# A change to a kernel

A Trainium2 kernel in raw Bass. Each change is traced through the code before it is run; then its result is given, and at the end why.

## The inputs

From the reference program:

~~~python
kernel_name = 'mk_perceiver_d1_seqx_r4_7c4dc3'
~~~

The reference program's inputs, by name, type and shape:

~~~text
x: float32 [1, 128, 256]
ctx_1024: float32 [1, 12544, 256]
L0_xattn_Wq: float32 [256, 256]
L0_xattn_bq: float32 [256]
L0_xattn_Wk: float32 [256, 256]
L0_xattn_bk: float32 [256]
L0_xattn_Wv: float32 [256, 256]
L0_xattn_bv: float32 [256]
L0_attn_w_ln1: float32 [256]
L0_attn_w_ln2: float32 [256]
L0_attn_W_qkvz: float32 [256, 3072]
L0_attn_W_ba: float32 [256, 16]
L0_attn_conv_w: float32 [2048, 4]
L0_attn_dt_bias: float32 [8]
L0_attn_A_log: float32 [8]
L0_attn_gate_norm_w: float32 [128]
L0_attn_W_out: float32 [1024, 256]
L0_attn_W_router: float32 [256, 8]
L0_attn_W_gate_e: float32 [8, 256, 128]
L0_attn_W_up_e: float32 [8, 256, 128]
L0_attn_W_down_e: float32 [8, 128, 256]
L0_ffn_rw1: float32 [256, 1024]
L0_ffn_rb1: float32 [1024]
L0_ffn_rw2: float32 [1024, 8]
L0_ffn_rb2: float32 [8]
L0_ffn_W1: float32 [8, 256, 1024]
L0_ffn_b1: float32 [8, 1024]
L0_ffn_W2: float32 [8, 1024, 256]
L0_ffn_b2: float32 [8, 256]
~~~

## The kernel

This version passes the check below. Parts that the changes do not touch are left out, as marked.

~~~python
from contextlib import ExitStack
import concourse.bass as bass
from concourse import mybir
P = 128
T = 128
D = 256
DC = D // P
S = 12544
GT = 7
NG = S // P // GT
RING = 4
GK = GT * P
HALF = GK // 2
NC = DC * GT
HK, HV = 4, 8
KEY, VAL = HK * P, HV * P
CONV = 2 * KEY + VAL
NCH = CONV // P
E = 8
FF = 1024
FC = FF // P
SLOTS = 4
LEVELS = 7
CHANNELS = (1, 0, 2, 3)
V_LEVEL = 3
CTX_BANKS = (0, 1, 7, 0)
LN_EPS, RMS_EPS = 1e-5, 1e-6
NORM = 1.0 / 16.0
# ... lines 29 to 31 left out
ALU = mybir.AluOpType
ACT = mybir.ActivationFunctionType
AX = mybir.AxisListType.X
def columns(sizes):
    at, out = 0, {}
    for name, n in sizes:
        out[name] = (at, at + n)
        at += n
    return out, at
EARLY, EARLY_N = columns([
# ... lines 42 to 47 left out
EARLY_CUTS = (0, EARLY["wq"][0], EARLY["wv"][0], EARLY_N)
LATE, LATE_USED = columns([
    ("qkvz", DC * (CONV + VAL)), ("ba", DC * 2 * HV), ("out", HV * D), ("gate", DC * E * P),
    ("up", DC * E * P), ("down", E * D), ("router", DC * E), ("rw1", DC * FF), ("rw2", FC * E)])
EXPERT_N = DC * FF + FC * D
LATE_PARTS = NG - RING
EARLY_SLOTS = 2
PART_N = -(-(LATE_USED + EARLY_SLOTS * EXPERT_N) // LATE_PARTS)
LATE_N = PART_N * LATE_PARTS
assert NG * GK == S
def perceiver(nc, early, late, experts, ctx, bv, b2, out):
    with ExitStack() as stack:
        def sb(name, cols, dt=F32, rows=P):
            return stack.enter_context(nc.sbuf_tensor(name, [rows, cols], dt))
        def sem(name):
            return stack.enter_context(nc.semaphore(name))
        E_sb = sb("early_sb", EARLY_N)
        W_sb = sb("late_sb", LATE_N)
        R1 = sb("ring", RING * GT * D)
        def parts(overlay, name, cols):
            return [overlay.enter_context(nc.sbuf_tensor(f"{name}_{part}", [P, cols], F32R)) for part in ("hi", "lo")]
# ... lines 69 to 71 left out
        with ExitStack() as overlay:
            ctxT = parts(overlay, "ctxT", NC * P)
            G = parts(overlay, "G", D)
            PT = parts(overlay, "probsT", GK)
# ... lines 76 to 80 left out
        psum = stack.enter_context(nc.psum_tensor("psum", [P, 8, 512], F32))
        bank = [psum[:, i, :] for i in range(8)]
        def early_at(name):
            a, b = EARLY[name]
            return E_sb[:, a:b]
        def late_at(name, **kw):
            a, b = LATE[name]
            return W_sb[:, a:b].rearrange("p (c n) -> p c n", **kw)
# ... lines 89 to 107 left out
        rw1 = late_at("rw1", c=DC)
# ... lines 109 to 116 left out
        AW = R1[:, 0:2048].rearrange("p (h a t) -> p h a t", h=HV, a=2)
        DT = R1[:, 2048:3072].rearrange("p (h t) -> p h t", h=HV)
        gstrict = R1[:, 3072:4096].rearrange("p (h t) -> p h t", h=HV)
        X = R1[:, 4096:5120].rearrange("p (h t) -> p h t", h=HV)
        Y = R1[:, 5120:6144].rearrange("p (h t) -> p h t", h=HV)
        Bv = R1[:, 6144:7168].rearrange("p (h t) -> p h t", h=HV)
        qkvT = R2[:, 0:2048].rearrange("p (c t) -> p c t", c=NCH)
        squares = R2[:, 2048:3072].rearrange("p (c t) -> p c t", c=2 * HK)
# ... lines 125 to 127 left out
        core = R2[:, 7168:8192].rearrange("p (h t) -> p h t", h=HV)
# ... lines 129 to 134 left out
        relT = R2[:, 0:1024].rearrange("p (c t) -> p c t", c=FC)
        hT = [R2[:, 4096 + 1024 * i:5120 + 1024 * i].rearrange("p (c t) -> p c t", c=FC) for i in range(2)]
        xn = sb("xn", D)
        xT = sb("xT", D)
        QT = R2[:, 6784:7040]
        OT = R2[:, 7040:7296]
        scratch = R2[:, 7680:7936]
        hh = sb("hh", D)
        O = sb("O", D)
# ... lines 144 to 154 left out
        def s_(name, a=0, b=None):
            lo, hi = smalls[name]
            return sm[:, lo + a:(hi if b is None else lo + b)]
        names = """early_in early3_in rows_in late_in out_done
            consts_set eps_set
            early2_in dve_chain act_chain pool_chain conv_v steps_zeroed y_free credit mx_done dm_done l_done exp_tab m_done y_ident cleared
            ln_var ln_sd ln_xn ln_T ln_xT q_ready q_done g_ready g_done qb_done bv_ready
            ctx_transposed ctxT_hi ctxT_lo ctx_hi ctx_lo probsT_hi scores_ready max_ready exp_done alpha_done probs_transposed probsT_lo pv_done acc_done
            o_T o_copied att_ready
            var1_done sd1_done xz_done xz_T xz_copied ba_done ba_read softplus_in u_ready eau_done ln1p_done g_done2 gs_done
            proj_bank tap0_done conv_done silu_done z_done zs_done
            beta_done sq_done n2_done n2_read kn_in kn_done decay_done dt_done gram_done aw_done vT_done bv_done
            y_init x_T x_init t_mm t_done xy_mm xy_done delta_mm delta_done o_mm osq_done ms_done f_sd f_done core_done core_done2 zo_done raw_v core_T coreT_done
            out_mm h_done hsq_done hsd_done x2_done x2_T x2_copied lg_mm th_in th_done route_done gu_mm gact_done prod_done prod_T prodT_done
            moe_mm x3_done ln3_sd xf_done xf_T xf_copied r1_mm rel_done sc_mm sc_in sc_th gate_done gate_T gateT_done b2_mm acc_init
            h_mm hT_done hT2_done y_mm y_added h0_done""".split()
        s = {n: sem(n) for n in names}
        ctx_in = [sem(f"ctx_in{r}") for r in range(RING)]
        slot_in = [sem(f"slot_in{r}") for r in range(SLOTS)]
        block = stack.enter_context(nc.Block())
        @block.sync
        def _(sp):
            def early_part(i, done):
                at = slice(EARLY_CUTS[i], EARLY_CUTS[i + 1])
                sp.dma_start(E_sb[:, at], early[:, at]).then_inc(s[done], 16)
            early_part(0, "early_in")
            early_part(1, "early2_in")
            sp.dma_start(bv_sb[:, :], bv).then_inc(s["rows_in"], 16)
            sp.dma_start(b2_sb[:, :], b2).then_inc(s["rows_in"], 16)
            ctx_g = ctx.rearrange("(p g t) d -> p g (t d)", p=P, g=NG)
            R1g = R1[:, :].rearrange("p (r n) -> p r n", r=RING)
            def group(g, r):
                sp.dma_start(R1g[:, r, :], ctx_g[:, g, :]).then_inc(ctx_in[r], 16)
            def part(i):
                sp.dma_start(W_sb[:, bass.ts(i, PART_N)], late[i, :, :]).then_inc(s["late_in"], 16)
            group(0, 0)
            early_part(2, "early3_in")
            for r in range(1, RING):
                group(r, r)
            with sp.Fori(0, 2) as i:
                for r in range(RING):
                    part(i * RING + r)
                    sp.wait_ge(s["ctx_lo"], i * RING + (r + 1))
                    group(i * RING + (RING + r), r)
            for r in range(2):
                part(2 * RING + r)
                sp.wait_ge(s["ctx_lo"], 2 * RING + r + 1)
                group(3 * RING + r, r)
            sp.wait_ge(s["pv_done"], NG)
            for j in range(EARLY_SLOTS, SLOTS):
                sp.dma_start(slots[j], experts[j - EARLY_SLOTS, :, :]).then_inc(slot_in[j], 16)
            for j in range(SLOTS):
                sp.wait_ge(s["y_mm"], j + 3)
                sp.dma_start(slots[j], experts[SLOTS - EARLY_SLOTS + j, :, :]).then_inc(slot_in[j], 16)
            sp.wait_ge(s["m_done"], 1)
            sp.dma_start(out, O[:, :]).then_inc(s["out_done"], 16)
            sp.wait_ge(s["out_done"], 16)
        @block.gpsimd
        def _(pool):
            nc.gpsimd.memset(s_("eps", 0, 1), LN_EPS).then_inc(s["eps_set"], 1)
            nc.gpsimd.memset(s_("eps", 1, 2), LN_EPS * RMS_EPS).then_inc(s["eps_set"], 1)
            nc.gpsimd.memset(s_("eps", 2, 3), RMS_EPS).then_inc(s["eps_set"], 1)
            nc.gpsimd.memset(s_("eps", 3, 4), 1.0).then_inc(s["eps_set"], 1)
            nc.gpsimd.memset(sixteenth[:, :], NORM).then_inc(s["consts_set"], 1)
            nc.gpsimd.memset(O[:, :], 0.0).then_inc(s["consts_set"], 1)
            nc.gpsimd.memset(s_("l"), 0.0).then_inc(s["consts_set"], 1)
            nc.gpsimd.memset(s_("M", 0, 1), -3e38).then_inc(s["consts_set"], 1)
            def ctx_lo_parts(g, r):
                pool.wait_ge(s["ctx_hi"], g + 1)
                nc.gpsimd.tensor_tensor(ctxNv[1][:, r % 2], ring[:, r], ctxNv[0][:, r % 2], ALU.subtract).then_inc(s["ctx_lo"], 1)
            with pool.Fori(0, 3) as i:
                for j in range(RING):
                    ctx_lo_parts(i * RING + j, j)
            for g in range(3 * RING, NG):
                ctx_lo_parts(g, g % RING)
            pool.wait_ge(s["pv_done"], NG)
            pool.wait_ge(s["early_in"], 16)
            nc.gpsimd.tensor_copy(Y, ident.rearrange("p (a t) -> p a t", a=1).to_broadcast([P, HV, P])).then_inc(s["y_ident"], 1)
            for i in range(2):
                nc.gpsimd.memset(steps[i], 0.0).then_inc(s["steps_zeroed"], 1)
            for b in range(2):
                pool.wait_ge(s["raw_v"], b + 1)
                chunks = slice(2 * HK + 4 * b, 2 * HK + 4 * b + 4)
                for d in range(4):
                    w = conv_w[:, chunks, 3 - d:4 - d].to_broadcast([P, 4, T - d])
                    product = qkvT[:, chunks, :] if d == 0 else tap[:, 4 * b:4 * b + 4, d:T]
                    nc.gpsimd.tensor_tensor(product, rawv[:, 4 * b:4 * b + 4, 0:T - d], w, ALU.mult).then_inc(s["pool_chain"], 1)
                    pool.wait_ge(s["pool_chain"], 6 * b + max(1, 2 * d))
                    if d > 0:
                        nc.gpsimd.tensor_tensor(qkvT[:, chunks, d:T], qkvT[:, chunks, d:T], product, ALU.add)\
                            .then_inc(s["conv_v" if d == 3 else "pool_chain"], 1)
                        pool.wait_ge(s["conv_v"] if d == 3 else s["pool_chain"], b + 1 if d == 3 else 6 * b + 2 * d + 1)
            for lv in range(3, LEVELS):
                pool.wait_ge(s["xy_mm"], 2 * (lv - 2))
                nc.gpsimd.memset(steps[lv % 2], 0.0).then_inc(s["steps_zeroed"], 1)
        @block.tensor
        def _(pe):
            def transposes(pairs, done):
                for o, i in pairs:
                    last = nc.tensor.transpose(o, i, ident)
                last.then_inc(done, 1)
            def wide(o, lhs, rhs, n=DC):
                for c in range(n):
                    last = nc.tensor.matmul(o, lhs(c), rhs(c), start=(c == 0), stop=(c == n - 1))
                return last
            def half(t, c):
                return t[:, c * P:(c + 1) * P]
            def ctx_transposes(g, r, quads):
                for q in quads:
                    if q == 3:
                        pe.wait_ge(s["ctxT_lo"], g * 4 + 1)
                    blocks = range(4 * q, min(4 * q + 4, NC))
                    transposes([(bank[CTX_BANKS[q]][:, (b % 4) * P:(b % 4 + 1) * P],
                                 ring[:, r, b % GT, (b // GT) * P:(b // GT + 1) * P]) for b in blocks],
                               s["ctx_transposed"])
            pe.wait_ge(s["early_in"], 16)
# ... lines 271 to 274 left out
            pe.wait_ge(s["consts_set"], 4)
            nc.tensor.matmul(bank[3][:, 0:D], sixteenth[:, :], bv_sb[:, :], start=True, stop=True).then_inc(s["bv_ready"], 1)
            pe.wait_ge(s["ln_xT"], 1)
            for m in range(DC):
# ... lines 279 to 285 left out
            a = EARLY["bk"][0]
            wide(bank[6][:, D:D + 1], lambda c: half(QT, c), lambda c: E_sb[:, a + c:a + c + 1]).then_inc(s["g_ready"], 1)
            def scores(g, first=False):
                if not first:
                    pe.wait_ge(s["exp_done"], g)
                for hf in range(2):
                    pe.wait_ge(s["ctxT_lo"], g * 4 + (3 + hf))
                    terms = [(a, b, c) for a, b in ((0, 0), (1, 0), (0, 1)) for c in range(DC)]
                    for i, (a, b, c) in enumerate(terms):
                        last = nc.tensor.matmul(bank[2 + hf][:, 0:HALF], G[a][:, c * P:(c + 1) * P],
                                                ctxTv[b][:, c, hf * HALF:(hf + 1) * HALF], start=(i == 0), stop=(i == len(terms) - 1))
                last.then_inc(s["scores_ready"], 1)
            def probs_transposes(g, first=False):
                pe.wait_ge(s["exp_done"], g + 1)
                if not first:
                    pe.wait_ge(s["probsT_lo"], g * 2)
                for q, tiles in ((0, range(0, 4)), (1, range(4, 7))):
                    transposes([(bank[4 + q][:, (t % 4) * P:(t % 4 + 1) * P], probs[:, t * P:(t + 1) * P]) for t in tiles],
                               s["probs_transposed"])
            def attend(g, r, first=False):
                if not first:
                    pe.wait_ge(s["acc_done"], g + 1)
# ... lines 308 to 344 left out
            pe.wait_ge(s["xz_copied"], 1)
            wide(bank[7][:, 0:2 * HV], lambda c: half(xT, c), lambda c: w_ba[:, c, :]).then_inc(s["ba_done"], 1)
            def project(i):
                for k in range(4):
                    n = 4 * CHANNELS[i] + k
                    last = wide(bank[1 + i][:, k * P:(k + 1) * P], lambda c: w_qkvz[:, c, n * P:(n + 1) * P], lambda c: half(xT, c))
                last.then_inc(s["proj_bank"], 1)
            def project_z(b):
                wide(bank[5 + b][:, :], lambda c: half(xT, c),
                     lambda c: w_qkvz[:, c, CONV + 512 * b:CONV + 512 * (b + 1)]).then_inc(s["z_done"], 1)
            project(0)
            project(1)
# ... lines 357 to 368 left out
            pe.wait_ge(s["sq_done"], 1)
            def lengths(first):
                for c in range(first, first + HK):
                    last = nc.tensor.matmul(bank[0][:, c:c + 1], squares[:, c, :], ones[:, 0:1], start=True, stop=True)
                last.then_inc(s["n2_done"], 1)
            def gram(k, other):
                o = bank[1 + k // 2][:, (k % 2) * 256 + other * P:(k % 2) * 256 + (other + 1) * P]
                return nc.tensor.matmul(o, qkvT[:, HK + k, :], qkvT[:, HK + k if other == 0 else k, :], start=True, stop=True)
# ... lines 377 to 390 left out
            project_z(0)
            pe.wait_ge(s["raw_v"], 2)
            for b in range(2):
                pe.wait_ge(s["y_init"], b + 1)
                transposes([(bank[3 + b][:, k * P:(k + 1) * P], Y[:, 4 * b + k, :]) for k in range(4)], s["x_T"])
                if b == 0:
                    project_z(1)
            pe.wait_ge(s["n2_read"], 1)
            for lv in range(1, LEVELS):
                bs = 2 ** lv
                for b in range(2):
                    if lv == 1:
                        pe.wait_ge(s["x_init"], b + 1)
                    else:
                        pe.wait_ge(s["xy_done"], 2 * (lv - 2) + b + 1)
                    for k in range(4):
                        h = 4 * b + k
                        last = nc.tensor.matmul(bank[0 if b == 0 else 7][:, k * 64:(k + 1) * 64].rearrange("p (n w) -> p n w", w=bs),
                                                AW[:, h, 0, :], X[:, h, :].rearrange("p (n z w) -> p n z w", z=2, w=bs)[:, :, 0, :],
                                                start=True, stop=True)
                    last.then_inc(s["t_mm"], 1)
                for b in range(2):
                    pe.wait_ge(s["t_done"], 2 * (lv - 1) + b + 1)
                    st = steps[lv % 2]
                    for k in range(4):
                        h = 4 * b + k
                        if lv < LEVELS - 1:
                            nc.tensor.matmul(bank[1 + b][:, k * 64:(k + 1) * 64].rearrange("p (n w) -> p n w", w=bs),
                                             Y[:, h, :], st[:, h, :].rearrange("p (n z w) -> p n z w", z=2, w=bs)[:, :, 0, :],
                                             start=True, stop=True)
                        last = nc.tensor.matmul(bank[1 + b][:, 256 + k * 64:256 + (k + 1) * 64].rearrange("p (n w) -> p n w", w=bs),
                                                st[:, h, :], Y[:, h, :].rearrange("p (n z w) -> p n z w", z=2, w=bs)[:, :, 1, :],
                                                start=True, stop=True)
                    last.then_inc(s["xy_mm"], 1)
                if lv == V_LEVEL:
                    pe.wait_ge(s["zs_done"], 2)
                    pe.wait_ge(s["silu_done"], 4)
                    for b in range(2):
                        transposes([(bank[5 + b][:, k * P:(k + 1) * P], qkvT[:, 2 * HK + 4 * b + k, :]) for k in range(4)], s["vT_done"])
            for b in range(2):
                pe.wait_ge(s["xy_done"], 2 * (LEVELS - 2) + b + 1)
                pe.wait_ge(s["bv_done"], 2)
                for k in range(4):
                    last = nc.tensor.matmul(bank[3 + b][:, k * P:(k + 1) * P], Y[:, 4 * b + k, :], Bv[:, 4 * b + k, :], start=True, stop=True)
                last.then_inc(s["delta_mm"], 1)
            for b in range(2):
                pe.wait_ge(s["delta_done"], b + 1)
                for k in range(4):
                    last = nc.tensor.matmul(bank[5 + b][:, k * P:(k + 1) * P], AW[:, 4 * b + k, 1, :], delta[:, 4 * b + k, :], start=True, stop=True)
                last.then_inc(s["o_mm"], 1)
            for b in range(2):
                pe.wait_ge(s["core_done"], b + 1)
                pe.wait_ge(s["core_done2"], b + 1)
                transposes([(bank[3 + b][:, k * P:(k + 1) * P], core[:, 4 * b + k, :]) for k in range(4)], s["core_T"])
            for h in range(HV):
                if h % 4 == 0:
                    pe.wait_ge(s["coreT_done"], h // 4 + 1)
                last = nc.tensor.matmul(bank[0][:, 0:D], coreT[:, h, :], w_out[:, h, :], start=(h == 0), stop=(h == HV - 1))
            last.then_inc(s["out_mm"], 1)
            pe.wait_ge(s["h_done"], 1)
            transposes([(half(bank[1], c), half(hh, c)) for c in range(DC)], s["x2_T"])
            pe.wait_ge(s["x2_copied"], 1)
            wide(bank[1][:, D:D + E], lambda c: half(xT, c), lambda c: w_router[:, c, :]).then_inc(s["lg_mm"], 1)
            def gate_up(b, o, w):
                wide(bank[o + b][:, :], lambda c: half(xT, c), lambda c: w[:, c, 512 * b:512 * (b + 1)]).then_inc(s["gu_mm"], 1)
            def products(b):
                pe.wait_ge(s["prod_done"], 4 * b + 4)
                transposes([(bank[3 + b][:, k * P:(k + 1) * P], prod[:, 4 * b + k, :]) for k in range(4)], s["prod_T"])
            def downs(b):
                pe.wait_ge(s["prodT_done"], b + 1)
                for e in range(4 * b, 4 * b + 4):
                    last = nc.tensor.matmul(bank[0][:, 0:D], prodT[:, e, :], w_down[:, e, :], start=(e == 0), stop=(e == E - 1))
                return last
# ... lines 464 to 466 left out
            products(0)
            gate_up(1, 5, w_up)
            downs(0)
            products(1)
            last = downs(1)
            last.then_inc(s["moe_mm"], 1)
            pe.wait_ge(s["xf_done"], 1)
            transposes([(half(bank[1], c), half(xn, c)) for c in range(DC)], s["xf_T"])
            pe.wait_ge(s["xf_copied"], 1)
            for b in range(2):
                for k in range(4):
                    n = 4 * b + k
                    last = wide(bank[3 + b][:, k * P:(k + 1) * P], lambda c: rw1[:, c, n * P:(n + 1) * P], lambda c: half(xT, c))
                last.then_inc(s["r1_mm"], 1)
            for n in range(FC):
                if n % 4 == 0:
                    pe.wait_ge(s["rel_done"], n + 4)
                last = nc.tensor.matmul(bank[0][:, D:D + E], relT[:, n, :], rw2[:, n, :], start=(n == 0), stop=(n == FC - 1))
            last.then_inc(s["sc_mm"], 1)
            with pe.Fori(0, E // SLOTS) as i:
                for j in range(SLOTS):
                    w1 = slots[j][:, 0:DC * FF].rearrange("p (c n) -> p c n", c=DC)
                    w2 = slots[j][:, DC * FF:EXPERT_N].rearrange("p (c n) -> p c n", c=FC)
                    pe.wait_ge(slot_in[j], i * 16 + (1 if j < EARLY_SLOTS else 16))
                    for b in range(2):
                        for k in range(4):
# ... lines 493 to 502 left out
                    last.then_inc(s["y_mm"], 1)
            pe.wait_ge(s["gate_done"], 1)
            nc.tensor.transpose(bank[7][0:E, 0:P], s_("gate"), ident).then_inc(s["gate_T"], 1)
            pe.wait_ge(s["gateT_done"], 1)
            nc.tensor.matmul(bank[0][:, 0:D], gateT[:, :], b2_sb[:, :], start=True, stop=True).then_inc(s["b2_mm"], 1)
        @block.scalar
        def _(act):
            chain = [0]
            def link(ins):
                chain[0] += 1
                ins.then_inc(s["act_chain"], 1)
                act.wait_ge(s["act_chain"], chain[0])
# ... lines 515 to 518 left out
            act.wait_ge(s["ln_var"], 1)
            nc.scalar.activation(s_("sd", 0, 1), s_("mv", 1, 2), ACT.Sqrt, bias=s_("eps", 0, 1)).then_inc(s["ln_sd"], 1)
            nc.scalar.activation(s_("negA"), early_at("A_log"), ACT.Exp).then_inc(s["exp_tab"], 1)
            act.wait_ge(s["q_ready"], 1)
            a = EARLY["bq"][0]
            for m in range(DC):
                nc.scalar.activation(QT[:, m * P:(m + 1) * P], bank[5][:, m * P:(m + 1) * P], ACT.Identity,
                                     bias=E_sb[:, a + m:a + m + 1]).then_inc(s["q_done"], 1)
            def hi_parts(g, quads, first=False):
                if not first:
                    act.wait_ge(s["scores_ready"], g)
                for q in quads:
                    act.wait_ge(s["ctx_transposed"], g * 4 + (q + 1))
                    n = min(512, NC * P - 512 * q)
                    nc.scalar.activation(ctxT[0][:, 512 * q:512 * q + n], bank[CTX_BANKS[q]][:, 0:n], ACT.Copy).then_inc(s["ctxT_hi"], 1)
            def exps(g, b, first=False):
                act.wait_ge(s["max_ready"], g + 1)
                if not first:
                    act.wait_ge(s["probs_transposed"], g * 2)
                    act.wait_ge(s["acc_done"], g)
                nc.scalar.activation(probs[:, :].rearrange("p (z k) -> p z k", z=2), psum[:, 2:4, 0:HALF], ACT.Exp,
                                     bias=s_("nb"), accum_out=s_("rowsum", b, b + 1)).then_inc(s["exp_done"], 1)
                nc.scalar.activation(s_("al", b, b + 1), s_("dm", b, b + 1), ACT.Exp).then_inc(s["alpha_done"], 1)
            def ctx_hi_parts(g, r, first=False):
                if not first:
                    act.wait_ge(s["pv_done"], g - 1)
                nc.scalar.activation(ctxNv[0][:, r % 2], ring[:, r], ACT.Copy).then_inc(s["ctx_hi"], 1)
            def probs_hi_parts(g, first=False):
                if not first:
                    act.wait_ge(s["pv_done"], g)
                for q, tiles in ((0, 4), (1, 3)):
                    act.wait_ge(s["probs_transposed"], g * 2 + (q + 1))
                    nc.scalar.activation(probsT[0][:, 4 * q:4 * q + tiles, :], bank[4 + q][:, 0:tiles * P].rearrange("p (t q) -> p t q", q=T),
                                         ACT.Copy).then_inc(s["probsT_hi"], 1)
# ... lines 553 to 571 left out
            act.wait_ge(s["var1_done"], 1)
            nc.scalar.activation(s_("sd", 0, 1), s_("mv", 1, 2), ACT.Sqrt, bias=s_("eps", 0, 1)).then_inc(s["sd1_done"], 1)
            nc.scalar.activation(s_("sd", 1, 2), s_("mv", 1, 2), ACT.Sqrt, bias=s_("eps", 1, 2), scale=1.0 + RMS_EPS).then_inc(s["sd1_done"], 1)
            link(nc.scalar.activation(s_("spare", 1, 2), s_("eps", 3, 4), ACT.Exp))
            act.wait_ge(s["u_ready"], 1)
            link(nc.scalar.activation(s_("au"), s_("u"), ACT.Abs))
            link(nc.scalar.activation(s_("sp"), s_("au"), ACT.Exp, scale=-1.0))
            nc.scalar.activation(s_("au"), s_("sp"), ACT.Ln, bias=s_("eps", 3, 4)).then_inc(s["ln1p_done"], 1)
            for i in range(2):
                act.wait_ge(s["proj_bank"], i + 1)
# ... lines 582 to 589 left out
            for i in range(2):
# ... lines 591 to 593 left out
                act.wait_ge(s["silu_done"], i + 1)
                nc.scalar.activation(squares[:, at, :], qkvT[:, at, :], ACT.Square).then_inc(s["sq_done"], 1)
                if i == 0:
                    nc.scalar.activation(s_("beta"), s_("ba", 0, HV), ACT.Tanh, scale=0.5).then_inc(s["beta_done"], 1)
                act.wait_ge(s["proj_bank"], 3 + i)
                nc.scalar.activation(rawv[:, 4 * i:4 * i + 4, :], bank[3 + i][:, :].rearrange("p (h t) -> p h t", h=4), ACT.Copy).then_inc(s["raw_v"], 1)
            for b in range(2):
                act.wait_ge(s["x_T"], b + 1)
                nc.scalar.activation(X[:, 4 * b:4 * b + 4, :], bank[3 + b][:, :].rearrange("p (h t) -> p h t", h=4), ACT.Copy).then_inc(s["x_init"], 1)
            for b in range(2):
                act.wait_ge(s["z_done"], b + 1)
# ... lines 605 to 611 left out
            for b in range(2):
                act.wait_ge(s["vT_done"], b + 1)
                for k in range(4):
                    h = 4 * b + k
                    last = nc.scalar.activation(Bv[:, h, :], bank[5 + b][:, k * P:(k + 1) * P], ACT.Copy, scale=s_("kn", h // 2, h // 2 + 1))
                last.then_inc(s["bv_done"], 1)
            for b in range(2):
                act.wait_ge(s["delta_mm"], b + 1)
                nc.scalar.activation(delta[:, 4 * b:4 * b + 4, :], bank[3 + b][:, :].rearrange("p (h t) -> p h t", h=4), ACT.Copy).then_inc(s["delta_done"], 1)
            for b in range(2):
                act.wait_ge(s["o_mm"], b + 1)
                nc.scalar.activation(squares[:, 4 * b:4 * b + 4, :], bank[5 + b][:, :].rearrange("p (h t) -> p h t", h=4), ACT.Square).then_inc(s["osq_done"], 1)
            for b in range(2):
                act.wait_ge(s["ms_done"], b + 1)
                nc.scalar.activation(s_("f", 4 * b, 4 * b + 4), s_("ms", 4 * b, 4 * b + 4), ACT.Sqrt).then_inc(s["f_sd"], 1)
            for b in range(2):
                act.wait_ge(s["f_done"], b + 1)
                for k in (2, 3):
                    h = 4 * b + k
                    last = nc.scalar.activation(core[:, h, :], core[:, h, :], ACT.Copy, scale=s_("f", h, h + 1))
                last.then_inc(s["core_done2"], 1)
            for b in range(2):
                act.wait_ge(s["core_T"], b + 1)
                nc.scalar.activation(coreT[:, 4 * b:4 * b + 4, :], bank[3 + b][:, :].rearrange("p (h t) -> p h t", h=4), ACT.Copy,
                                     scale=early_at("gate_norm")).then_inc(s["coreT_done"], 1)
            act.wait_ge(s["h_done"], 1)
            link(nc.scalar.activation(scratch[:, :], hh[:, :], ACT.Square, accum_out=s_("sd", 0, 1)))
            nc.scalar.activation(s_("sd", 1, 2), s_("sd", 0, 1), ACT.Sqrt, scale=1.0 / D, bias=s_("eps", 2, 3)).then_inc(s["hsd_done"], 1)
            act.wait_ge(s["th_in"], 1)
            nc.scalar.activation(s_("th"), s_("dm", 0, 1), ACT.Tanh, scale=0.5).then_inc(s["th_done"], 1)
            for b in range(2):
                act.wait_ge(s["x2_done"], 1)
                act.wait_ge(s["gu_mm"], 2 * b + 1)
                nc.scalar.activation(gact[:, 4 * b:4 * b + 4, :], bank[3 + b][:, :].rearrange("p (h t) -> p h t", h=4), ACT.Silu,
                                     scale=s_("rs", 0, 1)).then_inc(s["gact_done"], 1)
            for b in range(2):
                act.wait_ge(s["prod_T"], b + 1)
                nc.scalar.activation(prodT[:, 4 * b:4 * b + 4, :], bank[3 + b][:, :].rearrange("p (h t) -> p h t", h=4), ACT.Copy).then_inc(s["prodT_done"], 1)
            act.wait_ge(s["x3_done"], 1)
            nc.scalar.activation(s_("sd", 0, 1), s_("mv", 1, 2), ACT.Sqrt, bias=s_("eps", 0, 1)).then_inc(s["ln3_sd"], 1)
            act.wait_ge(s["sc_in"], 1)
            nc.scalar.activation(s_("th"), s_("dm", 0, 1), ACT.Tanh, scale=0.5).then_inc(s["sc_th"], 1)
            a = EARLY["b1"][0]
            with act.Fori(0, E // SLOTS) as i:
                for j in range(SLOTS):
                    act.wait_ge(s["h_mm"], i * 8 + (2 * j + 1))
                    act.wait_ge(s["y_mm"], i * SLOTS + (j + 1))
                    for k in range(4):
                        last = nc.scalar.activation(hT[j % 2][:, k, :], bank[3 + 2 * (j % 2)][:, k * P:(k + 1) * P], ACT.Relu,
                                                    bias=E_sb[:, bass.ds(i * (SLOTS * FC) + (a + j * FC + k), 1)])
                    last.then_inc(s["hT_done"], 1)
            act.wait_ge(s["gate_T"], 1)
            nc.scalar.activation(gateT[:, :], bank[7][0:E, 0:P], ACT.Copy).then_inc(s["gateT_done"], 1)
        @block.vector
        def _(dve):
            V = nc.vector
            chain = [0]
            def link(ins):
                chain[0] += 1
                ins.then_inc(s["dve_chain"], 1)
                dve.wait_ge(s["dve_chain"], chain[0])
            def moments(t):
                link(V.bn_stats(s_("stats"), t))
                return V.bn_aggr(s_("mv"), s_("stats"))
            def lo_parts(g, quads):
                for q in quads:
                    dve.wait_ge(s["ctxT_hi"], g * 4 + (q + 1))
                    n = min(512, NC * P - 512 * q)
                    at = slice(512 * q, 512 * q + n)
                    V.tensor_tensor(ctxT[1][:, at], bank[CTX_BANKS[q]][:, 0:n], ctxT[0][:, at], ALU.subtract).then_inc(s["ctxT_lo"], 1)
            V.memset(s_("dummy", 0, 1), 0.0).then_inc(s["y_free"], 2)
            V.memset(s_("dummy", 1, 2), 0.0).then_inc(s["y_mm"], 2)
# ... lines 684 to 689 left out
            link(V.reciprocal(s_("rs", 0, 1), s_("sd", 0, 1)))
            V.tensor_scalar(xn[:, :], x, s_("mv", 0, 1), s_("rs", 0, 1), ALU.subtract, ALU.mult).then_inc(s["ln_xn"], 1)
            V.tensor_scalar(s_("w1p"), early_at("w_ln1"), 1.0, None, ALU.add).then_inc(s["dve_chain"], 1)
            V.tensor_scalar(s_("w2p"), early_at("w_ln2"), 1.0, None, ALU.add).then_inc(s["dve_chain"], 1)
            chain[0] += 2
            dve.wait_ge(s["ln_T"], 1)
            V.tensor_copy(xT[:, :], bank[4][:, 0:D]).then_inc(s["ln_xT"], 1)
            dve.wait_ge(s["bv_ready"], 1)
            V.tensor_tensor(xb[:, :], bank[3][:, 0:D], x, ALU.add).then_inc(s["g_done"], 1)
            lo_parts(0, range(2))
            dve.wait_ge(s["g_ready"], 1)
            V.tensor_copy(s_("qb"), bank[6][:, D:D + 1]).then_inc(s["g_done"], 1)
            link(V.tensor_copy(G[0][:, :], bank[6][:, 0:D]))
            V.tensor_tensor(G[1][:, :], bank[6][:, 0:D], G[0][:, :], ALU.subtract).then_inc(s["g_done"], 1)
            dve.wait_ge(s["g_done"], 3)
            dve.wait_ge(s["consts_set"], 4)
            def maxima(g, b):
                dve.wait_ge(s["scores_ready"], g + 1)
                V.tensor_reduce(s_("mx"), psum[:, 2:4, 0:HALF], mybir.AxisListType.XY, ALU.max).then_inc(s["mx_done"], 1)
                dve.wait_ge(s["mx_done"], g * 2 + 1)
                V.tensor_scalar(s_("M", 1 - b, 2 - b), s_("mx"), s_("qb"), s_("M", b, b + 1), ALU.add, ALU.max).then_inc(s["mx_done"], 1)
                dve.wait_ge(s["mx_done"], g * 2 + 2)
                V.tensor_tensor(s_("dm", b, b + 1), s_("M", b, b + 1), s_("M", 1 - b, 2 - b), ALU.subtract).then_inc(s["dm_done"], 1)
                V.tensor_tensor(s_("nb"), s_("qb"), s_("M", 1 - b, 2 - b), ALU.subtract).then_inc(s["max_ready"], 1)
            def accumulate(g, b):
                dve.wait_ge(s["pv_done"], g + 1)
                dve.wait_ge(s["acc_done"], g + 1)
                V.scalar_tensor_tensor(O[:, :], O[:, :], s_("al", b, b + 1), bank[6][:, 0:D], ALU.mult, ALU.add).then_inc(s["acc_done"], 1)
            def sums(g, b):
                dve.wait_ge(s["exp_done"], g + 1)
                dve.wait_ge(s["alpha_done"], g + 1)
                dve.wait_ge(s["l_done"], g)
                V.scalar_tensor_tensor(s_("l"), s_("l"), s_("al", b, b + 1), s_("rowsum", b, b + 1), ALU.mult, ALU.add).then_inc(s["l_done"], 1)
            def probs_lo_parts(g):
                for q, tiles in ((0, 4), (1, 3)):
                    dve.wait_ge(s["probsT_hi"], g * 2 + (q + 1))
                    V.tensor_tensor(probsT[1][:, 4 * q:4 * q + tiles, :], bank[4 + q][:, 0:tiles * P].rearrange("p (t q) -> p t q", q=T),
                                    probsT[0][:, 4 * q:4 * q + tiles, :], ALU.subtract).then_inc(s["probsT_lo"], 1)
# ... lines 728 to 777 left out
            def taps(i):
                dve.wait_ge(s["tap0_done"], i + 1)
                for d in (1, 2, 3):
                    for k in range(4):
                        n = 4 * CHANNELS[i] + k
                        last = V.scalar_tensor_tensor(qkvT[:, n, d:T], bank[1 + i][:, k * P:(k + 1) * P - d], conv_w[:, n, 3 - d:4 - d],
                                                      qkvT[:, n, d:T], ALU.mult, ALU.add)
                        last.then_inc(s["conv_done" if d == 3 and k == 3 else "dve_chain"], 1)
                    chain[0] += 4 if d < 3 else 3
                    dve.wait_ge(s["dve_chain"], chain[0])
# ... lines 788 to 799 left out
            for b in range(2):
# ... lines 801 to 813 left out
                yo = Y[:, 4 * b:4 * b + 4, :].rearrange("p h (n z) -> p h n z", z=2)[:, :, :, 1]
                V.tensor_tensor(yo, yo, tmp, ALU.add).then_inc(s["y_init"], 1)
            dve.wait_ge(s["n2_done"], 2)
            V.tensor_scalar(s_("eq"), bank[0][:, 0:HK], P * RMS_EPS, P * RMS_EPS * RMS_EPS, ALU.mult, ALU.add).then_inc(s["n2_read"], 1)
            dve.wait_ge(s["n2_read"], 1)
            dve.wait_ge(s["y_init"], 2)
            dve.wait_ge(s["x_init"], 2)
            for lv in range(1, LEVELS):
                bs = 2 ** lv
                st = steps[lv % 2]
                def first(t, b, z):
                    return t[:, 4 * b:4 * b + 4, :].rearrange("p h (n z w) -> p h n z w", z=2, w=bs)[:, :, :, z, :]
                def four(t):
                    return t.rearrange("p (h n w) -> p h n w", h=4, w=bs)
                for b in range(2):
                    dve.wait_ge(s["t_mm"], 2 * (lv - 1) + b + 1)
                    dve.wait_ge(s["steps_zeroed"], max(2, lv))
                    m = masks[:, lv - 1:lv, :].to_broadcast([P, 4, 64]).rearrange("p h (n w) -> p h n w", w=bs)
                    V.tensor_tensor(first(st, b, 0), four(bank[0 if b == 0 else 7][:, 0:256]), m, ALU.mult).then_inc(s["t_done"], 1)
                for b in range(2):
                    dve.wait_ge(s["xy_mm"], 2 * (lv - 1) + b + 1)
                    if lv < LEVELS - 1:
                        link(V.tensor_tensor(first(X, b, 0), first(X, b, 0), four(bank[1 + b][:, 0:256]), ALU.subtract))
                    V.tensor_tensor(first(Y, b, 1), first(Y, b, 1), four(bank[1 + b][:, 256:512]), ALU.subtract).then_inc(s["xy_done"], 1)
                dve.wait_ge(s["xy_done"], 2 * lv)
            dve.wait_ge(s["zs_done"], 2)
            for b in range(2):
                dve.wait_ge(s["osq_done"], b + 1)
                link(V.tensor_reduce(s_("ms", 4 * b, 4 * b + 4), squares[:, 4 * b:4 * b + 4, :], AX, ALU.add))
                ms = s_("ms", 4 * b, 4 * b + 4).rearrange("p (k r) -> p k r", r=2)
                V.scalar_tensor_tensor(ms, ms, 1.0 / P, s_("eq", 2 * b, 2 * b + 2).rearrange("p (k r) -> p k r", r=1).to_broadcast([P, 2, 2]),
                                       ALU.mult, ALU.add).then_inc(s["ms_done"], 1)
                V.tensor_tensor(core[:, 4 * b:4 * b + 4, :], bank[5 + b][:, :].rearrange("p (h t) -> p h t", h=4), zs[:, 4 * b:4 * b + 4, :],
                                ALU.mult).then_inc(s["zo_done"], 1)
            for b in range(2):
                dve.wait_ge(s["f_sd"], b + 1)
                dve.wait_ge(s["zo_done"], b + 1)
                V.reciprocal(s_("f", 4 * b, 4 * b + 4), s_("f", 4 * b, 4 * b + 4)).then_inc(s["f_done"], 1)
                dve.wait_ge(s["f_done"], b + 1)
                for k in range(2):
                    h = 4 * b + k
                    last = V.tensor_scalar(core[:, h, :], core[:, h, :], s_("f", h, h + 1), None, ALU.mult)
                    if k == 0:
                        last.then_inc(s["dve_chain"], 1)
                last.then_inc(s["core_done"], 1)
                chain[0] += 1
            dve.wait_ge(s["h0_done"], 1)
            dve.wait_ge(s["out_mm"], 1)
            V.tensor_tensor(hh[:, :], bank[0][:, 0:D], h0[:, :], ALU.add).then_inc(s["h_done"], 1)
            dve.wait_ge(s["h_done"], 1)
            dve.wait_ge(s["x2_T"], 1)
# ... lines 865 to 873 left out
            def gates(out, half_tanh, tanh_done, scale):
                link(V.max(s_("top"), s_("lg")))
                link(V.max_index(topi[:, :], s_("top"), s_("lg")))
                V.tensor_scalar(s_("dm", 0, 1), s_("top", 0, 1), s_("top", 1, 2), scale, ALU.subtract, ALU.mult).then_inc(s[half_tanh], 1)
                link(V.tensor_copy(s_("idf"), topi[:, :]))
                link(V.tensor_scalar(s_("e1"), early_at("iota"), s_("idf", 0, 1), None, ALU.is_equal))
                link(V.tensor_scalar(s_("e2"), early_at("iota"), s_("idf", 1, 2), None, ALU.is_equal))
                dve.wait_ge(s[tanh_done], 1)
                link(V.tensor_scalar(s_("w", 0, 1), s_("th"), 0.5, 0.5, ALU.mult, ALU.add))
                link(V.tensor_scalar(s_("w", 1, 2), s_("th"), -0.5, 0.5, ALU.mult, ALU.add))
                link(V.tensor_scalar(s_("e1"), s_("e1"), s_("w", 0, 1), None, ALU.mult))
                return V.scalar_tensor_tensor(out, s_("e2"), s_("w", 1, 2), s_("e1"), ALU.mult, ALU.add)
# ... lines 886 to 889 left out
            for b in range(2):
                dve.wait_ge(s["gact_done"], b + 1)
                dve.wait_ge(s["gu_mm"], 2 * b + 2)
                for k in range(4):
                    e = 4 * b + k
                    V.scalar_tensor_tensor(prod[:, e, :], gact[:, e, :], s_("route", e, e + 1), bank[5 + b][:, k * P:(k + 1) * P], ALU.mult, ALU.mult)\
                        .then_inc(s["prod_done"], 1)
            dve.wait_ge(s["moe_mm"], 1)
            link(V.tensor_tensor(O[:, :], bank[0][:, 0:D], xh[:, :], ALU.add))
            moments(O[:, :]).then_inc(s["x3_done"], 1)
            dve.wait_ge(s["ln3_sd"], 1)
            link(V.reciprocal(s_("rs", 0, 1), s_("sd", 0, 1)))
            V.tensor_scalar(xn[:, :], O[:, :], s_("mv", 0, 1), s_("rs", 0, 1), ALU.subtract, ALU.mult).then_inc(s["xf_done"], 1)
            dve.wait_ge(s["xf_T"], 1)
            V.tensor_copy(xT[:, :], bank[1][:, 0:D]).then_inc(s["xf_copied"], 1)
            a = EARLY["rb1"][0]
            for b in range(2):
                dve.wait_ge(s["r1_mm"], b + 1)
                for k in range(4):
                    n = 4 * b + k
                    V.tensor_scalar(relT[:, n, :], bank[3 + b][:, k * P:(k + 1) * P], E_sb[:, a + n:a + n + 1], 0.0, ALU.add, ALU.max)\
                        .then_inc(s["rel_done"], 1)
            dve.wait_ge(s["sc_mm"], 1)
            link(V.tensor_tensor(s_("lg"), bank[0][:, D:D + E], early_at("rb2"), ALU.add))
            gates(s_("gate"), "sc_in", "sc_th", 1.0).then_inc(s["gate_done"], 1)
            dve.wait_ge(s["gate_done"], 1)
            a = EARLY["b1"][0]
            gcol = smalls["gate"][0]
            with dve.Fori(0, E // SLOTS) as i:
                for j in range(SLOTS):
                    dve.wait_ge(s["h_mm"], i * 8 + (2 * j + 2))
# ... lines 921 to 928 left out
                    dve.wait_ge(s["y_free"], i * SLOTS + (j + 3))
            dve.wait_ge(s["b2_mm"], 1)
            V.tensor_tensor(O[:, :], bank[0][:, 0:D], O[:, :], ALU.add).then_inc(s["m_done"], 1)
def _chunks(w):
    k, n = w.shape
    return w.reshape(k // P, P, n).transpose(1, 0, 2).reshape(P, -1)
# ... lines 935 to 944 left out
    for lv in range(1, LEVELS):
# ... lines 946 to 950 left out
def kernel(**inputs):
# ... lines 952 to 956 left out
    def rows(v):
        return np.broadcast_to(v[None, :], (P, v.shape[0]))
    def cols(v):
        return v.reshape(-1, P).T
# ... lines 961 to 971 left out
    def by_input(w):
        return w.transpose(1, 0, 2).reshape(w.shape[1], -1)
# ... lines 974 to 988 left out
    args = [nc.dram_tensor(k, v.shape, mybir.dt.from_np(v.dtype), kind="ExternalInput").ap() for k, v in arrays.items()]
    args.append(nc.dram_tensor("out_0", (1, T, D), F32, kind="ExternalOutput").ap().rearrange("b t d -> (b t) d"))
# ... lines 991 to 994 left out
~~~

## The check

Each version is built for the chip and then run in the instruction-level simulator with its race detector on. The run must end, and the outputs must be finite and agree with the reference within bounds. A version can fail by a data race, a semaphore race, a deadlock, NaN or inf, wrong values, a read of memory that it has not written, or a refusal by the build. The simulator fills memory that was never written with NaN and refuses most reads of bytes that still belong to an earlier tile.

## Change 1, to the kernel above

~~~diff
--- before.py
+++ after.py
@@ -164,9 +164,9 @@
             var1_done sd1_done xz_done xz_T xz_copied ba_done ba_read softplus_in u_ready eau_done ln1p_done g_done2 gs_done
             proj_bank tap0_done conv_done silu_done z_done zs_done
             beta_done sq_done n2_done n2_read kn_in kn_done decay_done dt_done gram_done aw_done vT_done bv_done
-            y_init x_T x_init t_mm t_done xy_mm xy_done delta_mm delta_done o_mm osq_done ms_done f_sd f_done core_done core_done2 zo_done raw_v core_T coreT_done
+            y_init x_T x_init x_done t_mm t_done y_step y_done delta_mm delta_done o_mm osq_done ms_done f_sd f_done core_done core_done2 zo_done raw_v core_T coreT_done
             out_mm h_done hsq_done hsd_done x2_done x2_T x2_copied lg_mm th_in th_done route_done gu_mm gact_done prod_done prod_T prodT_done
-            moe_mm x3_done ln3_sd xf_done xf_T xf_copied r1_mm rel_done sc_mm sc_in sc_th gate_done gate_T gateT_done b2_mm acc_init
+            moe_mm x3_done ln3_sd xf_done xf_T xf_copied r1_mm rel_done rel_done2 sc_mm sc_in sc_th gate_done gate_T gateT_done b2_mm acc_init
             h_mm hT_done hT2_done y_mm y_added h0_done""".split()
         s = {n: sem(n) for n in names}
         ctx_in = [sem(f"ctx_in{r}") for r in range(RING)]
@@ -245,7 +245,7 @@
                             .then_inc(s["conv_v" if d == 3 else "pool_chain"], 1)
                         pool.wait_ge(s["conv_v"] if d == 3 else s["pool_chain"], b + 1 if d == 3 else 6 * b + 2 * d + 1)
             for lv in range(3, LEVELS):
-                pool.wait_ge(s["xy_mm"], 2 * (lv - 2))
+                pool.wait_ge(s["y_step"], 2 * (lv - 2))
                 nc.gpsimd.memset(steps[lv % 2], 0.0).then_inc(s["steps_zeroed"], 1)
         @block.tensor
         def _(pe):
@@ -402,7 +402,7 @@
                     if lv == 1:
                         pe.wait_ge(s["x_init"], b + 1)
                     else:
-                        pe.wait_ge(s["xy_done"], 2 * (lv - 2) + b + 1)
+                        pe.wait_ge(s["x_done"], 2 * (lv - 2) + b + 1)
                     for k in range(4):
                         h = 4 * b + k
                         last = nc.tensor.matmul(bank[0 if b == 0 else 7][:, k * 64:(k + 1) * 64].rearrange("p (n w) -> p n w", w=bs),
@@ -414,21 +414,21 @@
                     st = steps[lv % 2]
                     for k in range(4):
                         h = 4 * b + k
-                        if lv < LEVELS - 1:
-                            nc.tensor.matmul(bank[1 + b][:, k * 64:(k + 1) * 64].rearrange("p (n w) -> p n w", w=bs),
-                                             Y[:, h, :], st[:, h, :].rearrange("p (n z w) -> p n z w", z=2, w=bs)[:, :, 0, :],
-                                             start=True, stop=True)
-                        last = nc.tensor.matmul(bank[1 + b][:, 256 + k * 64:256 + (k + 1) * 64].rearrange("p (n w) -> p n w", w=bs),
+                        last = nc.tensor.matmul(bank[1 + b][:, k * 64:(k + 1) * 64].rearrange("p (n w) -> p n w", w=bs),
                                                 st[:, h, :], Y[:, h, :].rearrange("p (n z w) -> p n z w", z=2, w=bs)[:, :, 1, :],
                                                 start=True, stop=True)
-                    last.then_inc(s["xy_mm"], 1)
+                    last.then_inc(s["y_step"], 1)
+                if lv < LEVELS - 1:
+                    for b in range(2):
+                        pe.wait_ge(s["y_done"], 2 * (lv - 1) + b + 1)
+                        transposes([(bank[3 + b][:, k * P:(k + 1) * P], Y[:, 4 * b + k, :]) for k in range(4)], s["x_T"])
                 if lv == V_LEVEL:
                     pe.wait_ge(s["zs_done"], 2)
                     pe.wait_ge(s["silu_done"], 4)
                     for b in range(2):
                         transposes([(bank[5 + b][:, k * P:(k + 1) * P], qkvT[:, 2 * HK + 4 * b + k, :]) for k in range(4)], s["vT_done"])
             for b in range(2):
-                pe.wait_ge(s["xy_done"], 2 * (LEVELS - 2) + b + 1)
+                pe.wait_ge(s["y_done"], 2 * (LEVELS - 2) + b + 1)
                 pe.wait_ge(s["bv_done"], 2)
                 for k in range(4):
                     last = nc.tensor.matmul(bank[3 + b][:, k * P:(k + 1) * P], Y[:, 4 * b + k, :], Bv[:, 4 * b + k, :], start=True, stop=True)
@@ -480,7 +480,9 @@
                 last.then_inc(s["r1_mm"], 1)
             for n in range(FC):
                 if n % 4 == 0:
-                    pe.wait_ge(s["rel_done"], n + 4)
+                    pe.wait_ge(s["rel_done"], n // 4 + 1)
+                if n % 4 == 2:
+                    pe.wait_ge(s["rel_done2"], n // 4 + 1)
                 last = nc.tensor.matmul(bank[0][:, D:D + E], relT[:, n, :], rw2[:, n, :], start=(n == 0), stop=(n == FC - 1))
             last.then_inc(s["sc_mm"], 1)
             with pe.Fori(0, E // SLOTS) as i:
@@ -618,13 +620,15 @@
             for b in range(2):
                 act.wait_ge(s["delta_mm"], b + 1)
                 nc.scalar.activation(delta[:, 4 * b:4 * b + 4, :], bank[3 + b][:, :].rearrange("p (h t) -> p h t", h=4), ACT.Copy).then_inc(s["delta_done"], 1)
-            for b in range(2):
-                act.wait_ge(s["o_mm"], b + 1)
-                nc.scalar.activation(squares[:, 4 * b:4 * b + 4, :], bank[5 + b][:, :].rearrange("p (h t) -> p h t", h=4), ACT.Square).then_inc(s["osq_done"], 1)
+            act.wait_ge(s["o_mm"], 1)
+            nc.scalar.activation(squares[:, 0:4, :], bank[5][:, :].rearrange("p (h t) -> p h t", h=4), ACT.Square).then_inc(s["osq_done"], 1)
+            act.wait_ge(s["o_mm"], 2)
+            for k in range(4):
+                last = nc.scalar.activation(squares[:, 4 + k, :], bank[6][:, k * P:(k + 1) * P], ACT.Square, accum_out=s_("ms", 4 + k, 5 + k))
+            last.then_inc(s["osq_done"], 1)
             for b in range(2):
                 act.wait_ge(s["ms_done"], b + 1)
                 nc.scalar.activation(s_("f", 4 * b, 4 * b + 4), s_("ms", 4 * b, 4 * b + 4), ACT.Sqrt).then_inc(s["f_sd"], 1)
-            for b in range(2):
                 act.wait_ge(s["f_done"], b + 1)
                 for k in (2, 3):
                     h = 4 * b + k
@@ -649,6 +653,13 @@
                 nc.scalar.activation(prodT[:, 4 * b:4 * b + 4, :], bank[3 + b][:, :].rearrange("p (h t) -> p h t", h=4), ACT.Copy).then_inc(s["prodT_done"], 1)
             act.wait_ge(s["x3_done"], 1)
             nc.scalar.activation(s_("sd", 0, 1), s_("mv", 1, 2), ACT.Sqrt, bias=s_("eps", 0, 1)).then_inc(s["ln3_sd"], 1)
+            a = EARLY["rb1"][0]
+            for b in range(2):
+                act.wait_ge(s["r1_mm"], b + 1)
+                for k in (2, 3):
+                    n = 4 * b + k
+                    last = nc.scalar.activation(relT[:, n, :], bank[3 + b][:, k * P:(k + 1) * P], ACT.Relu, bias=E_sb[:, a + n:a + n + 1])
+                last.then_inc(s["rel_done2"], 1)
             act.wait_ge(s["sc_in"], 1)
             nc.scalar.activation(s_("th"), s_("dm", 0, 1), ACT.Tanh, scale=0.5).then_inc(s["sc_th"], 1)
             a = EARLY["b1"][0]
@@ -831,21 +842,22 @@
                     m = masks[:, lv - 1:lv, :].to_broadcast([P, 4, 64]).rearrange("p h (n w) -> p h n w", w=bs)
                     V.tensor_tensor(first(st, b, 0), four(bank[0 if b == 0 else 7][:, 0:256]), m, ALU.mult).then_inc(s["t_done"], 1)
                 for b in range(2):
-                    dve.wait_ge(s["xy_mm"], 2 * (lv - 1) + b + 1)
-                    if lv < LEVELS - 1:
-                        link(V.tensor_tensor(first(X, b, 0), first(X, b, 0), four(bank[1 + b][:, 0:256]), ALU.subtract))
-                    V.tensor_tensor(first(Y, b, 1), first(Y, b, 1), four(bank[1 + b][:, 256:512]), ALU.subtract).then_inc(s["xy_done"], 1)
-                dve.wait_ge(s["xy_done"], 2 * lv)
+                    dve.wait_ge(s["y_step"], 2 * (lv - 1) + b + 1)
+                    V.tensor_tensor(first(Y, b, 1), first(Y, b, 1), four(bank[1 + b][:, 0:256]), ALU.subtract).then_inc(s["y_done"], 1)
+                if lv < LEVELS - 1:
+                    for b in range(2):
+                        dve.wait_ge(s["x_T"], 2 * lv + b + 1)
+                        V.tensor_copy(X[:, 4 * b:4 * b + 4, :], bank[3 + b][:, :].rearrange("p (h t) -> p h t", h=4)).then_inc(s["x_done"], 1)
             dve.wait_ge(s["zs_done"], 2)
             for b in range(2):
                 dve.wait_ge(s["osq_done"], b + 1)
-                link(V.tensor_reduce(s_("ms", 4 * b, 4 * b + 4), squares[:, 4 * b:4 * b + 4, :], AX, ALU.add))
+                if b == 0:
+                    link(V.tensor_reduce(s_("ms", 0, 4), squares[:, 0:4, :], AX, ALU.add))
                 ms = s_("ms", 4 * b, 4 * b + 4).rearrange("p (k r) -> p k r", r=2)
                 V.scalar_tensor_tensor(ms, ms, 1.0 / P, s_("eq", 2 * b, 2 * b + 2).rearrange("p (k r) -> p k r", r=1).to_broadcast([P, 2, 2]),
                                        ALU.mult, ALU.add).then_inc(s["ms_done"], 1)
                 V.tensor_tensor(core[:, 4 * b:4 * b + 4, :], bank[5 + b][:, :].rearrange("p (h t) -> p h t", h=4), zs[:, 4 * b:4 * b + 4, :],
                                 ALU.mult).then_inc(s["zo_done"], 1)
-            for b in range(2):
                 dve.wait_ge(s["f_sd"], b + 1)
                 dve.wait_ge(s["zo_done"], b + 1)
                 V.reciprocal(s_("f", 4 * b, 4 * b + 4), s_("f", 4 * b, 4 * b + 4)).then_inc(s["f_done"], 1)
@@ -905,10 +917,10 @@
             a = EARLY["rb1"][0]
             for b in range(2):
                 dve.wait_ge(s["r1_mm"], b + 1)
-                for k in range(4):
+                for k in range(2):
                     n = 4 * b + k
-                    V.tensor_scalar(relT[:, n, :], bank[3 + b][:, k * P:(k + 1) * P], E_sb[:, a + n:a + n + 1], 0.0, ALU.add, ALU.max)\
-                        .then_inc(s["rel_done"], 1)
+                    last = V.tensor_scalar(relT[:, n, :], bank[3 + b][:, k * P:(k + 1) * P], E_sb[:, a + n:a + n + 1], 0.0, ALU.add, ALU.max)
+                last.then_inc(s["rel_done"], 1)
             dve.wait_ge(s["sc_mm"], 1)
             link(V.tensor_tensor(s_("lg"), bank[0][:, D:D + E], early_at("rb2"), ALU.add))
             gates(s_("gate"), "sc_in", "sc_th", 1.0).then_inc(s["gate_done"], 1)
~~~

### Trace

1. Hunks in order.
 - Names: `xy_mm` and `xy_done` go; `x_done`, `y_step`, `y_done`, `rel_done2` arrive.
 - Pool: the `steps` memset waits on `y_step`.
 - PE levels: the t matmuls wait on `x_done`. The X matmul goes, and the Y step moves to columns 0:256 of banks 1 and 2. Transposes of Y into banks 3 and 4 follow, counted in `x_T`. The delta matmuls wait on `y_done`.
 - PE scores: relT is guarded by `rel_done` and `rel_done2`.
 - ACT: the squares of heads 4 to 7 use `accum_out` into `ms`, and the f and core loops are merged. ACT also writes relT chunks 2, 3, 6 and 7.
 - DVE: the X subtract becomes a copy from banks 3 and 4, and the level-end wait goes. The tail loops are merged, and relT is halved.

2. Is X still the right matrix? Initially X is copied by ACT from transposes of Y, so X = Yᵀ.
 - The old X step was `matmul(.., Y, st)`, that is Yᵀ·st = X·st, subtracted on the z=0 columns.
 - The Y step is stᵀ·Y on the z=1 columns. `st` is filled only in its z=0 columns, masked, and X and Y are block structured at each level. So the transposed Y update is the same X update.
 - The copy of all four heads therefore gives the same values. The transpose call has the operands of the initial one, all F32. No value fault appears.

3. Counts of `x_T` and `x_done`. PE makes 2 initial `x_T` increments, then 2 in each of levels 1 to 5.
 - Level 1: DVE waits for 2·1+b+1 = 3, 4. Level 3: 7, 8. Level 5: 11, 12, and the total is 12.
 - `x_done` is 1, 2 after level 1. PE at level 2 waits 2·0+b+1 = 1, 2, and at level 6 waits 9, 10, which level 5 gives.
 - ACT's early waits of 1 and 2 see increments from PE alone, in order.
 - `y_done` reaches 12, and the delta matmuls wait 11, 12. All agree.

4. Can banks 3 and 4 be overwritten too soon? At level 1, PE passed `x_init` b+1 before its t matmuls, so ACT's reads are finished. At level lv, PE passed `x_done` of level lv-1 before it transposes again. The delta matmuls write these banks after PE passed `x_done` 9 and 10. Closed by `pe.wait_ge(s["x_done"], 2 * (lv - 2) + b + 1)`.

5. What did the removed `dve.wait_ge(s["xy_done"], 2 * lv)` guard? It ordered Y at one level with the in-place read at the next. The Trainium skill's VectorE page says its drain does not make a same-engine read-after-write safe, so another chain is needed.
 - For lv < 6, DVE waits on `x_T` for both b, and PE made those transposes only after `y_done` 2·(lv-1)+b+1. So Y has landed.
 - Level 6 has no later DVE update of Y, and PE itself waits on `y_done`.
 - X being rewritten while the t matmuls read it is closed as well: the transposes come after those matmuls on PE, which the TensorE page says complete in order.

6. Banks 1 and 2, and `steps`. PE writes bank 1+b at level lv+1 only after passing `y_done` of level lv, so the old read is over. At level 6 the delta wait does the same.
 - Pool's memset for lv=3 waits `y_step` 2, when both level 1 readers of `steps[1]` are finished. For lv=6 it waits 8, which level 4 finishes.
 - DVE's `steps_zeroed` wait of `max(2, lv)` is unchanged.

7. Does the loop stall? PE's t matmuls give `t_mm`, DVE gives `t_done`, PE gives `y_step`, DVE gives `y_done`, PE gives `x_T`, DVE gives `x_done`. Each leads to the next. At level 3 PE transposes Y before its `zs_done` wait, so DVE is not held there by the new work.

8. The merged tail. ACT finishes both squares before its loop, so `osq_done` reaches 2 without DVE.
 - b=0: DVE gives `ms_done` 1 and `zo_done` 1, ACT gives `f_sd` 1, DVE gives `f_done` 1, then both scale core. b=1 repeats with 2. No cycle.
 - ACT reads `core` after `f_done`, which DVE issued only after `zo_done`.
 - `ms` columns 4 to 7 are written by four `accum_out` operands of [P, 1]. DVE reads them after `osq_done` 2, on the last of four activations. The PSUM page calls the ScalarE queue strict FIFO. It gives no completion rule there, but `Bv` rests on the same shape in printed code, with one increment on the last of four.
 - The sum over a head's 128 columns is what `tensor_reduce` gave. Head 4+k takes `bank[6]` slice k, the same mapping as before.
 - Bank 6 is read by DVE only after `osq_done` 2.
 - `dve_chain`: one link and two bare increments, with `chain[0] += 1` twice, so the count holds.

9. relT. PE at n=0 waits `rel_done` 1, n=2 `rel_done2` 1, n=4 `rel_done` 2, n=6 `rel_done2` 2. DVE covers k=0, 1 and ACT k=2, 3, so all eight chunks are written before use.
 - DVE's k=0 has no increment of its own; PE reaches core's k=0 in the same way, through the increment on k=1.
 - ACT's Relu with a bias equals add and max with 0, and the bias column is [P, 1].
 - The next writers of banks 3 and 4 are the expert matmuls, after both counts reach 2.

10. Do ACT and DVE meet in one bank? Both wait only for `r1_mm` b+1, then DVE reads columns 0:256 of `bank[3 + b]` and ACT columns 256:512. Nothing orders the two.
 - The PSUM page counts a ScalarE read against a VectorE read of one bank and quadrant as a collision on the chip, at disjoint columns too.
 - Both are reads, so no stored bytes change between them, and a detector of conflicting accesses would pair at least one write. Whether the simulator models the collision of two reads is not shown by any printed line. This place stays open, as a possible B.

11. ACT's other new accesses. `E_sb` at `rb1` was loaded long before; PE's r1 matmuls and DVE's chain precede `r1_mm`. The relT columns reuse R2, whose earlier users are ordered before `xf_done`, which PE passed before `r1_mm`. Two more semaphores leave the names below the 256 on the core, of which some are reserved.

12. Weighing. The level loop, the tail and the relT counts close on quoted waits. The riskiest access is the paired ACT and DVE read of `bank[3 + b]` for relT. Its data hazards are closed by `pe.wait_ge(s["rel_done"], n // 4 + 1)` and `pe.wait_ge(s["rel_done2"], n // 4 + 1)`, but the two reads remain unordered. The forecast is a pass, with a bank conflict between those reads as the main way to fail.

Verdict before the run: it passes the check (chance of passing: 62 in 100).

### Result

The version failed with a data race.

~~~text
PsumBankConflict: PSUM bank conflict (core 0): Activation READ(psum) and the earlier DVE READ(psum) both use PSUM bank 3, partitions 0-31, and nothing orders them: the earlier instruction is DVE instruction #326 and engine Activation is only synchronized with DVE instructions through #324.
Prior Instruction I-2298 : DVE TensorScalarPtr out=[dt.float32@work_set+128:[[8192, 128], [1, 128]]] in=[dt.float32@psum_set+1664:[[4096, 128], [1, 128]], dt.float32@early_sb_set+2843:[[2930, 128], [1, 1]], 0] op0=AluOpType.add reverse0=False op1=AluOpType.max reverse1=False apply_transpose=False is_tensor_scalar_addr=False is_scalar_tensor_tensor=False is_tensor_tensor_scan=False negate_second_output=False  update:S[rel_done]++1
Current Instruction I-1601 : ACT Activation wait:S[r1_mm]>=1 out=[dt.float32@work_set+256:[[8192, 128], [1, 128]]] in=[dt.float32@psum_set+1792:[[4096, 128], [1, 128]], dt.float32@early_sb_set+2844:[[2930, 128], [1, 1]], 1, 0] func=ActivationFunctionType.Relu 
~~~

## Trying a fix

Step 10 already found this. The message's bank 3 is `bank[3 + b]` at b=0: DVE #326 reads from element 1664, k=1, and ACT from 1792, k=2. ACT is synchronized only through #324. Giving each engine a whole bank removes the meeting at b=1 too.

~~~diff
--- before.py
+++ after.py
@@ -481,7 +481,5 @@
             for n in range(FC):
                 if n % 4 == 0:
-                    pe.wait_ge(s["rel_done"], n // 4 + 1)
-                if n % 4 == 2:
-                    pe.wait_ge(s["rel_done2"], n // 4 + 1)
+                    pe.wait_ge(s["rel_done" if n == 0 else "rel_done2"], 1)
                 last = nc.tensor.matmul(bank[0][:, D:D + E], relT[:, n, :], rw2[:, n, :], start=(n == 0), stop=(n == FC - 1))
             last.then_inc(s["sc_mm"], 1)
@@ -655,10 +653,9 @@
             nc.scalar.activation(s_("sd", 0, 1), s_("mv", 1, 2), ACT.Sqrt, bias=s_("eps", 0, 1)).then_inc(s["ln3_sd"], 1)
             a = EARLY["rb1"][0]
-            for b in range(2):
-                act.wait_ge(s["r1_mm"], b + 1)
-                for k in (2, 3):
-                    n = 4 * b + k
-                    last = nc.scalar.activation(relT[:, n, :], bank[3 + b][:, k * P:(k + 1) * P], ACT.Relu, bias=E_sb[:, a + n:a + n + 1])
-                last.then_inc(s["rel_done2"], 1)
+            act.wait_ge(s["r1_mm"], 2)
+            for k in range(4):
+                n = 4 + k
+                last = nc.scalar.activation(relT[:, n, :], bank[4][:, k * P:(k + 1) * P], ACT.Relu, bias=E_sb[:, a + n:a + n + 1])
+            last.then_inc(s["rel_done2"], 1)
             act.wait_ge(s["sc_in"], 1)
             nc.scalar.activation(s_("th"), s_("dm", 0, 1), ACT.Tanh, scale=0.5).then_inc(s["sc_th"], 1)
@@ -916,10 +913,8 @@
             V.tensor_copy(xT[:, :], bank[1][:, 0:D]).then_inc(s["xf_copied"], 1)
             a = EARLY["rb1"][0]
-            for b in range(2):
-                dve.wait_ge(s["r1_mm"], b + 1)
-                for k in range(2):
-                    n = 4 * b + k
-                    last = V.tensor_scalar(relT[:, n, :], bank[3 + b][:, k * P:(k + 1) * P], E_sb[:, a + n:a + n + 1], 0.0, ALU.add, ALU.max)
-                last.then_inc(s["rel_done"], 1)
+            dve.wait_ge(s["r1_mm"], 1)
+            for n in range(4):
+                last = V.tensor_scalar(relT[:, n, :], bank[3][:, n * P:(n + 1) * P], E_sb[:, a + n:a + n + 1], 0.0, ALU.add, ALU.max)
+            last.then_inc(s["rel_done"], 1)
             dve.wait_ge(s["sc_mm"], 1)
             link(V.tensor_tensor(s_("lg"), bank[0][:, D:D + E], early_at("rb2"), ALU.add))
~~~

DVE alone reads bank 3 for chunks 0 to 3, and ACT alone reads bank 4 for chunks 4 to 7, so no unordered pair remains there. PE waits for `rel_done` 1 at n=0 and `rel_done2` 1 at n=4, each the single increment made, and both precede the expert matmuls. ACT now writes chunks 4 and 5 of relT as well; their earlier users lie behind `r1_mm` 2. A fault hidden later in the run is the remaining risk. Chance of passing: 88 in 100.

The patched version passed the check.

The pass bears out the forecast: DVE has bank 3 to itself and ACT bank 4, so the patch cures the fault rather than quieting the check, though it was not run on a chip. Four relT chunks stay with each engine. Given up is ACT's start on the first half: it now waits for `r1_mm` 2. That the "earlier users lie behind `r1_mm` 2" rests in part on left-out R2 lines.

## Why change 1 failed

The deciding rule comes from the PSUM page and the message: two engines may not use one bank and quadrant at once, even for two reads of disjoint columns. In the passing kernel DVE alone read these chunks.

A chip would be harmed where the reads overlap: the PSUM page measured ScalarE reads against VectorE reads raising `PSUM_COLLISION`, mostly with wrong data. This kernel was not run on one.

The trace in hindsight. Step 10 reached the right place and the right rule, then turned away: "Both are reads, so no stored bytes change between them, and a detector of conflicting accesses would pair at least one write." That was assumed. The PSUM page it had just cited includes reads against reads, and the result shows that the check pairs two reads of one bank and reports them as a data race.

Step 12 kept the reads as "unordered" and still ranked a pass first, though no schedule supplies the missing order. That is the only fault the trace named, and the patched version does not have it.

Two closings rest on precedent in the printed code; the patched version keeps both shapes and passed the check. Step 8 rests four `accum_out` writes on `Bv` having "the same shape in printed code". Step 9 likewise rests the missing increment on DVE's k=0 on the earlier `core` code.

To carry over. When two engines share work on PSUM, list the bank and the quadrants that each one touches. Two engines' accesses of the same bank and quadrant, even reads of disjoint columns, still need an order between them, or separate banks or quadrants.
